# A change to a kernel

A Trainium2 kernel in raw Bass. Each change is traced through the code before it is run; then its result is given, and at the end why.

## The kernel

This version passes the check below. Parts that the changes do not touch are left out, as marked.

~~~python
import math
from contextlib import ExitStack
import concourse.bass as bass
from concourse import mybir
def audio_tower(nc, t, out):
    f32 = mybir.dt.float32
    f32r = mybir.dt.float32r
    ALU = mybir.AluOpType
    ACT = mybir.ActivationFunctionType
    AX = mybir.AxisListType.X
    B, L, D = out.shape
    CB = 4
    NCH = B // CB
    NP = NCH // 2
    CT = CB * L
    TOK = B * L
    G = L + 1
    NS = 16
    NE = 6
    HID = 512
    HT = HID // D
# ... lines 22 to 28 left out
    LG0 = 400
    TS = 128
    NTILE = (TOK + NE * (TS - 1)) // TS
    NTILE += NTILE % 2
    NTHR = -(-TOK // TS)
    SCALE = float(D // HEADS) ** -0.5
    EPS = 1e-5
# ... lines 36 to 45 left out
    with ctx:
        def sb(name, shape, dt=f32):
            return ctx.enter_context(nc.sbuf_tensor("s_" + name, shape, dt))
        def sem(name):
            return ctx.enter_context(nc.semaphore(name))
        xfm = sb("xfm", [128, TOK])
        xnfm = sb("xnfm", [128, TOK])
        H = sb("H", [L, B, D])
        cols = sb("cols", [128, NCOL])
        rows = sb("rows", [128, 4, D])
        ident = sb("ident", [128, 128])
# ... lines 57 to 63 left out
        stat = sb("stat", [L, 2, CB, 6])
        mv = sb("mv", [L, 2, CB, 2])
        rstd = sb("rstd", [L, 2, CB])
        rstd2 = sb("rstd2", [L, 2, CB])
        pa = sb("pa", [L, 2, CB])
        mhalf = sb("mhalf", [L, CB])
        xs = sb("xs", [L, 2, CB, D])
# ... lines 71 to 74 left out
        A_neg = sb("A_neg", [128, NS])
        A_c = sb("A_c", [128, NS])
        gate = sb("gate", [L, B])
        slot = sb("slot", [L, B], mybir.dt.uint32)
# ... lines 79 to 86 stand in the diff
        def take(*shape, parts=128):
            n = 1
            for s in shape:
                n *= s
            view = R[0:parts, taken[0]:taken[0] + n]
            taken[0] += n
            assert taken[0] <= R_COLS
            if len(shape) > 1:
                ax = "abcd"[:len(shape)]
                view = view.rearrange("p (" + " ".join(ax) + ") -> p " + " ".join(ax),
                                      **{x: s for x, s in zip(ax, shape)})
            return view
        def bank(b, parts=128, n=CT):
# ... lines 100 to 111 left out
        def wait_apart(eng, s, value):
            eng.wait_ge(s, value)
            eng.sem_inc(apart, 1)
        class Tally:
            def __init__(self, eng, s):
                self.eng, self.sem, self.base, self.n = eng, s, 0, 0
            def add(self, ins):
                self.n += 1
                return ins.then_inc(self.sem, 1)
            def wait(self, apart=False):
                (wait_apart(self.eng, self.sem, self.base + self.n) if apart
                 else self.eng.wait_ge(self.sem, self.base + self.n))
            def loop(self, trips, per):
                start = self.base + self.n
                with self.eng.Fori(0, trips) as i:
                    self.base, self.n = start + i * per, 0
                    yield i
                    assert self.n == per, (self.n, per)
                self.base, self.n = start + trips * per, 0
        def stage_end(eng, k):
            eng.drain().then_inc(stage_done, 1)
            eng.wait_ge(stage_done, 4 * k)
        def fm(tile, c):
            return tile[:, bass.ds(c * CT, CT)]
        def seqs(tile, c):
            return tile[:, bass.ds(c * CB, CB), :]
        def col(name, k=0):
            return cols[:, at[name] + k:at[name] + k + 1]
        class Norm:
            def __init__(self, tag, n):
                self.n = n
                self.var_ready = sem(tag + "_var_ready")
                self.rstd_ready = sem(tag + "_rstd_ready")
                self.xs_ready = sem(tag + "_xs_ready")
# ... lines 146 to 151 stand in the diff
            step.wait(True)
            for j in range(CB):
                ins = dve.bn_aggr(mv[:, u, j, :], stat[:, u, j, :])
            ins.then_inc(nm.var_ready, 1)
        def norm_pool(pool, nm, step, u, c, ready, two):
            step.add(pool.tensor_scalar(pa[:, u, :], mv[:, u, :, 1], 1.0, EPS, ALU.mult, ALU.add))
            step.wait()
            last = pool.tensor_tensor(rstd[:, u, :], pa[:, u, :], mhalf[:, :], ALU.pow)
            if two:
                step.add(last)
                step.wait()
                step.add(pool.tensor_tensor(pa[:, u, :], rstd[:, u, :], rstd[:, u, :], ALU.mult))
                step.wait()
                step.add(pool.tensor_tensor(pa[:, u, :], pa[:, u, :], mv[:, u, :, 1], ALU.mult))
                step.wait(True)
                step.add(pool.tensor_scalar(pa[:, u, :], pa[:, u, :], 1.0, EPS, ALU.mult, ALU.add))
                step.wait()
# ... lines 169 to 181 stand in the diff
            if keep is None:
                wait_apart(act, nm.xT_ready, nm.n * (c + 1))
            for j in range(CB):
# ... lines 185 to 191 stand in the diff
                if w:
                    pe.wait_ge(nm.xs1_ready, c + 3)
                else:
                    pe.wait_ge(nm.xs_ready, c + 1)
                pe.wait_ge(nm.xT_free, nm.n * c + w + 1)
# ... lines 197 to 199 left out
                ins.then_inc(nm.xT_ready, 1)
        def norm_copies(act, nm, u, c, banks, scale=None, bias=None, dst=xfm, hi=None):
            for w in range(nm.n):
                wait_apart(act, nm.xT_ready, 2 * nm.n + nm.n * c + w + 1)
# ... lines 204 to 211 left out
                ins.then_inc(nm.xT_free, 1)
        fresh()
        w_emb = take(4, 2, D)
        xg = take(2, 4, CB * G)
# ... lines 216 to 223 stand in the diff
        mv0 = take(2, CB, 2, parts=L)
        rstd0 = take(2, CB, parts=L)
# ... lines 226 to 238 left out
        NPAIR = NS // 2
# ... lines 240 to 264 left out
        lg = take(B, NE, parts=L)
        nC = Norm("c", 1)
        hm_mm = sem("hm_mm")
        sig_ready = sem("sig_ready")
        hm_free = sem("hm_free")
        cF_ready = sem("cF_ready")
# ... lines 271 to 278 stand in the diff
        r3 = take(B, parts=L)
# ... lines 280 to 308 stand in the diff
        xt_ready = [sem("xt_ready0"), sem("xt_ready1")]
        xT_mm = sem("xT_mm")
# ... lines 311 to 315 left out
        o_mm = sem("o_mm")
        ot_ready = sem("ot_ready")
# ... lines 318 to 323 stand in the diff
        W_AT = R_COLS - B * D - W_COLS
        taken[0] = W_AT
# ... lines 326 to 392 left out
        def _(sp):
            sp.dma_start(w_emb, t["w_emb"]).then_inc(w_emb_ready, 16)
            for u in range(2):
                sp.dma_start(xg[:, u], t["xg"][u]).then_inc(xg_ready[u], 16)
            sp.dma_start(cols[:, :], t["cols"]).then_inc(cols_ready, 16)
            sp.dma_start(ident[:, :], t["ident"]).then_inc(wload, 16)
            sp.dma_start(rows[:, :, :], t["rows"]).then_inc(wload, 16)
            sp.dma_start(wprep[:, 0:3, :], t["w_full"]).then_inc(wload, 16)
            sp.dma_start(wprep[0:64, 3, :], t["key_WT"]).then_inc(wload, 16)
            sp.dma_start(wprep[0:64, 4, 0:64], t["M_T"]).then_inc(wload, 16)
            sp.dma_start(wprep[0:64, 5, :], t["recall_W"]).then_inc(wload, 16)
            sp.dma_start(keyb[:, :], t["key_b"]).then_inc(wload, 16)
            sp.dma_start(smallw[:, 0:NE + NPART], t["smallw"]).then_inc(wload, 16)
            sp.dma_start(prio[:, :], t["prio"]).then_inc(wload, 16)
            with sp.Fori(1, NP) as i:
                for u in range(2):
# ... lines 409 to 434 stand in the diff
                    sp.dma_start(out[bass.ds((i * 2 + u) * CB, CB)].rearrange("b l d -> l b d"), fo[:, u])\
                        .then_inc(out_done[u], 16)
            for u in range(2):
                sp.wait_ge(out_done[u], 16 * (NP + 1))
        @block.gpsimd
        def _(pool):
# ... lines 441 to 449 stand in the diff
                    wait_apart(pool, nA0[0], i * 2 + u + 1)
                    step.add(pool.tensor_scalar(pa[:, u, :], mv0[:, u, :, 1], 1.0, EPS, ALU.mult, ALU.add))
                    step.wait()
                    pool.tensor_tensor(rstd0[:, u, :], pa[:, u, :], mhalf[:, :], ALU.pow).then_inc(nA0[1], 1)
            def rstd_stream(i):
                for u in range(2):
                    wait_apart(pool, nA.var_ready, i * 2 + u + 1)
# ... lines 457 to 466 left out
            for i in step.loop(NP - 1, step.n - before_0):
                rstd_embed(i + 1)
# ... lines 469 to 475 stand in the diff
            def add_state(n, u):
                wait_apart(pool, prod_ready, n + 1)
                pool.dma_start(Y[:, :], bufC[:, u], accum_op=ALU.add, max_dma_last_dim=TOK // 2 * 4)\
                    .then_inc(Y_added, 16)
                pool.wait_ge(Y_added, 16 * n + 16)
            with pool.Fori(0, NPAIR - 1) as i:
# ... lines 482 to 510 stand in the diff
            def add_experts(f, lo, hi, first_wait=None):
                for layer, e, j in FFN[lo:hi]:
                    if (layer, j) == (2, FT - 1):
# ... lines 514 to 518 left out
                        a3, t3 = (x.rearrange("p (j l) -> p j l", j=CB) for x in (facc, ftmp[:, e % 2]))
                        other = bb.rearrange("p (j o) -> p j o", o=1).to_broadcast([D, CB, L]) if e == 0 else a3
# ... lines 521 to 527 stand in the diff
                    pool.tensor_tensor(z[:, 1, 0:NPART], euler, z[:, 0, 0:NPART], ALU.pow).then_inc(rt_exp, 1)
                if att:
# ... lines 530 to 537 stand in the diff
                    add_experts(f, 0, 17, c - 1 if out else None)
                if att:
                    for o in range(1, K):
                        wait_apart(pool, pb_free, c * K + o + 1)
                        pool.tensor_tensor(pv[:, u], pv[:, u], pv_t[:, o % 2], ALU.add).then_inc(pv_add, 1)
                        if o < K - 1:
                            wait_apart(pool, pv_add, c * (K - 1) + o)
                    if ffn:
                        add_experts(f, 17, 27)
                    wait_apart(pool, nF.var_ready, c + 1)
# ... lines 548 to 561 stand in the diff
            pool_chunk(NCH - 2, 0)
            pool_chunk(NCH - 1, 1, nxt=False)
            pool_chunk(NCH, 0, att=False)
            stage_end(pool, 5)
        @block.scalar
        def _(act):
            act.wait_ge(cols_ready, 16)
            act.activation(A_pos[:, :], cols[:, at["A_log"]:at["A_log"] + NS], ACT.Exp).then_inc(prep_act, 1)
            act.sem_inc(y_fm_ready, 2)
            act.sem_inc(nA.xT_free, 2)
            def load_table(func, k):
                act.activation(unused[:, k:k + 1], ident[:, 0:1], func)
# ... lines 574 to 584 left out
            act.sem_inc(nA.xs1_ready, 2)
# ... lines 586 to 620 left out
            def silus(i, first=False):
                for u in range(2):
                    n = i * 2 + u
                    act.wait_ge(B_free, n + 1)
                    for h in range(NH):
                        wait_apart(act, bc_mm, n * 2 * NH + h + 1)
                        act.activation(group(bufB, u, h), psum[:, h * HB:(h + 1) * HB, 0:CT], ACT.Silu,
                                       bias=cols[:, bass.ds(n + at["B_b"], 1)], scale=1.0,
# ... lines 629 to 631 left out
                    for h in range(NH):
                        wait_apart(act, bc_mm, n * 2 * NH + NH + h + 1)
                        act.activation(group(bufC, u, h), psum[:, h * HB:(h + 1) * HB, 0:CT], ACT.Silu,
                                       bias=cols[:, bass.ds(n + at["C_b"], 1)], scale=1.0).then_inc(bc_free, 1)
# ... lines 636 to 647 left out
            act.sem_inc(nC.xT_free, 2)
            def gates(i):
                for u in range(2):
                    act.wait_ge(hm_mm, i * 2 + u + 1)
                    act.wait_ge(hm_free, i * 2 + u + 1)
                    act.activation(sig[:, u], bank(2 + u), ACT.Sigmoid, bias=col("gate_b"), scale=1.0)\
# ... lines 654 to 660 stand in the diff
            act.sem_inc(nC.xs1_ready, 2)
            gates(0)
            gates(1)
            with act.Fori(1, NP - 1) as i:
                gates(i + 1)
# ... lines 666 to 674 stand in the diff
                act.wait_ge(hT_mm, t + 1)
                act.wait_ge(h_mm, t + 3)
                act.activation(hid[:, u], psum[:, 2 + u, 0:HID], ACT.Gelu).then_inc(hid_ready, 1)
            def rows_out(t, u, stored=None):
                if stored is not None:
                    act.wait_ge(ot_stored[u], stored)
                act.wait_ge(o_mm, t + 3)
                act.activation(ot[:, u], psum[:, 6 + u, 0:D], ACT.Copy).then_inc(ot_ready, 1)
# ... lines 683 to 694 left out
            act.sem_inc(nE.xT_free, 2)
# ... lines 696 to 698 left out
            act.sem_inc(nF.xT_free, 2)
            act.sem_inc(f_free, 2)
            def gelus(f, lo, hi):
                for layer, e, j in FFN[lo:hi]:
                    if layer == 1:
# ... lines 704 to 707 left out
                        act.activation(fh[0:kk, e % 3, j], bank(j % 2 if e % 2 == 0 else (j + 1) % 2, kk), ACT.Gelu,
                                       bias=col("b1", 2 * e + j) if j < 2 else b1b[:, e:e + 1], scale=1.0)\
                            .then_inc(f_free, 1)
            def act_chunk(c, u, att=True, ffn=True, nxt=True):
                f = c - 1
                if att:
                    for k, b in enumerate((6, 7, 3)):
                        act.wait_ge(qkv_mm, c * 3 + k + 1)
                        act.activation(qkv[:, u, k], bank(b), ACT.Identity,
                                       bias=qb if k == 0 else col("qkv_b", k),
                                       scale=SCALE if k == 0 else 1.0).then_inc(qkv_ready, 1)
# ... lines 719 to 752 left out
        def _(dve):
# ... lines 754 to 816 left out
            before_1 = step.n
# ... lines 818 to 900 left out
            dve.sem_inc(hm_free, 2)
            dve.sem_inc(cT_free, 2)
            dve.sem_inc(lg_free, 2)
            def memory_read(i):
                for u in range(2):
                    c = i * 2 + u
                    dve.wait_ge(sig_ready, c + 1)
                    dve.wait_ge(cT_ready, c + 1)
                    step.add(dve.scalar_tensor_tensor(cF[:, u], bank(u), mem_b[:, 0:1], sig[:, u], ALU.add, ALU.mult))
                    step.wait()
                    dve.sem_inc(hm_free, 1)
                    dve.tensor_tensor(cF[:, u], cF[:, u], fm(Y, c), ALU.add).then_inc(cF_ready, 1)
            def onto_stream(i):
                for u in range(2):
                    c = i * 2 + u
                    dve.wait_ge(cT_ready, c + 3)
# ... lines 917 to 967 stand in the diff
            step.wait()
            tt(r1, r1, r4, ALU.mult)
            tt(r3, r3, r4, ALU.mult)
            tt(r3, r3, r1, ALU.add)
            step.add(dve.tensor_scalar(r3, r3, 1e-9, None, ALU.add))
            step.wait()
# ... lines 974 to 1013 stand in the diff
                dve.wait_ge(hT_mm, t + 3)
                dve.tensor_copy(hidT[:, u].rearrange("p j t -> p (j t)"), psum[:, 4 + u, 0:HID]).then_inc(hidT_ready, 1)
# ... lines 1016 to 1021 left out
            hidden_copy(NTILE - 2, 0)
# ... lines 1023 to 1029 stand in the diff
                step.add(dve.tensor_tensor(seqs(H, c), seqs(H, c), seqs(OG, c), ALU.add))
                step.wait(True)
                norm_stats(dve, nE, step, seqs(H, c), u)
            def normed_e(c, u):
                dve.wait_ge(nE.rstd_ready, c + 1)
                norm_apply(dve, nE, u, c)
            dve.sem_inc(fo_free, 2)
            dve.sem_inc(facc_add, 2)
            for u in range(2):
                dve.sem_inc(out_done[u], 16)
# ... lines 1040 to 1185 left out
            before_1 = step.n
# ... lines 1187 to 1196 left out
        def _(pe):
# ... lines 1198 to 1220 left out
            def to_fm(nm, i, banks):
                for u in range(2):
                    norm_transposes(pe, nm, u, i * 2 + u, banks)
# ... lines 1224 to 1279 left out
            pe.sem_inc(cT_ready, 2)
            pe.sem_inc(nC.xT_ready, 2)
            def read_memory(i):
                for u in range(2):
                    c = i * 2 + u
                    pe.wait_ge(hm_free, c + 1)
                    pe.matmul(bank(u), w_mem[:, :], fm(Y, c), start=True, stop=True)
                    pe.matmul(bank(2 + u), wprep[:, 2, :], fm(Y, c), start=True, stop=True).then_inc(hm_mm, 1)
            def memory_tm(i):
                for u in range(2):
                    c = i * 2 + u
                    pe.wait_ge(cF_ready, c + 1)
                    pe.wait_ge(cT_free, c + 1)
                    for j in range(CB):
                        ins = pe.transpose(bank_tm(4 + u)[:, j, :], cF[:, u, j * L:(j + 1) * L], ident[:, :])
                    ins.then_inc(cT_ready, 1)
            def logits(i):
                for u in range(2):
                    c = i * 2 + u
                    pe.wait_ge(nC.xT_free, 2 + c + 1)
                    pe.wait_ge(lg_free, c + 1)
                    for j in range(CB):
                        ins = pe.matmul(psum[0:L, 6 + u, LG0 + j * NE:LG0 + (j + 1) * NE],
                                        lgx[:, u, j * L:(j + 1) * L], smallw[:, 0:NE], start=True, stop=True)
                    ins.then_inc(lg_mm, 1)
            pe.sem_inc(lg_mm, 2)
# ... lines 1306 to 1328 stand in the diff
                if keep:
                    pe.reg_mov(e_old[u], e_new[u])
                pe.reg_load(e_new[u], tile_e[0:1, bass.ds(t, 1)])
# ... lines 1332 to 1343 left out
            def layer2(t, u, e):
                pe.wait_ge(hidT_ready, t + 1)
                pe.wait_ge(ot_ready, t + 1)
                for j in range(HT):
# ... lines 1348 to 1354 stand in the diff
                layer1(t, u, expert(e_new[u]))
                if more:
# ... lines 1357 to 1378 left out
            pe.sem_inc(nE.xT_ready, 2)
# ... lines 1380 to 1383 left out
            def ffn(f, lo, hi):
# ... lines 1385 to 1495 left out
def kernel(**inp):
# ... lines 1497 to 1500 left out
    B, S, C = a["x"].shape
    L = (S - 16) // 8 + 1
    G, D, CB, NS, NE, K, HEADS = L + 1, 128, 4, 16, 6, 7, 16
    f = np.float32
    def c_(x):
        return np.ascontiguousarray(x)
# ... lines 1507 to 1529 left out
    t["smallw"] = c_(np.concatenate([a["L0_ffn_w_gating"], a["L1_ffn_router_w"].T], axis=1))
    t["prio"] = c_(np.broadcast_to(np.arange(16, 0, -1).astype(f)[None], (128, 16)))
# ... lines 1532 to 1541 stand in the diff
    cw = a["L0_attn_C_W"].reshape(D, D, NS).transpose(2, 0, 1)
    t["wBC"] = c_(np.stack([bw, cw], axis=2).reshape(NS // 2, 2, D, 2, D).transpose(0, 2, 1, 3, 4))
    t["w1"] = c_(a["L0_ffn_w1"].transpose(1, 0, 2))
# ... lines 1545 to 1563 left out
    parts = [(6,), (5, 1), (4, 2), (4, 1, 1), (3, 3), (3, 2, 1), (3, 1, 1, 1), (2, 2, 2), (2, 2, 1, 1),
             (2, 1, 1, 1, 1), (1, 1, 1, 1, 1, 1)]
# ... lines 1566 to 1578 left out
~~~

## The check

Each version is built for the chip and then run in the instruction-level simulator with its race detector on. The run must end, and the outputs must be finite and agree with the reference within bounds. A version can fail by a data race, a semaphore race, a deadlock, NaN or inf, wrong values, a read of memory that it has not written, or a refusal by the build. The simulator fills memory that was never written with NaN and refuses most reads of bytes that still belong to an earlier tile.

## Change 1, to the kernel above

~~~diff
--- before.py
+++ after.py
@@ -79,8 +79,12 @@
         R_COLS = 10 * TOK + 1
         R = sb("R", [128, R_COLS])
         psum = ctx.enter_context(nc.psum_tensor("psum", [128, 8, 512], f32))
-        x_sorted = nc.dram_tensor("x_sorted", (NTILE * TS, D), f32, kind="Internal").ap()
-        y_sorted = nc.dram_tensor("y_sorted", (NTILE * TS, D), f32, kind="Internal").ap()
+        XD = D + 4
+        RX = TOK + TS
+        EMPTY = NE // 2 * RX
+        XROWS = EMPTY + (NTILE - TOK // TS) * TS
+        x_sorted = nc.dram_tensor("x_sorted", (XROWS, XD), f32, kind="Internal").ap()
+        y_rows = nc.dram_tensor("y_rows", (TOK + XROWS, D), f32, kind="Internal").ap()
         taken = [0]
         def fresh():
             taken[0] = 0
@@ -146,6 +150,7 @@
                 self.xs1_ready = sem(tag + "_xs1_ready")
                 self.xT_ready = sem(tag + "_xT_ready")
                 self.xT_free = sem(tag + "_xT_free")
+                self.rstd, self.rstd2 = rstd, rstd2
         def norm_stats(dve, nm, step, src, u):
             for j in range(CB):
                 step.add(dve.bn_stats(stat[:, u, j, :], src[:, j, :]))
@@ -169,13 +174,21 @@
                 wait_apart(pool, nm.xs1_ready, c + 1)
                 last = pool.tensor_tensor(rstd2[:, u, :], pa[:, u, :], mhalf[:, :], ALU.pow)
             last.then_inc(ready, 1)
+        def norm_args(dve, step, u):
+            var = mv[:, u, :, 1]
+            step.add(dve.tensor_scalar(pa2[:, u, 0, :], var, EPS, None, ALU.add))
+            step.add(dve.tensor_scalar(pa2[:, u, 1, :], var, 1.0 + EPS, EPS * EPS, ALU.mult, ALU.add))
+            step.wait(True)
+            step.add(dve.reciprocal(inv2, pa2[:, u, 0, :]))
+            step.wait()
+            return dve.tensor_tensor(pa2[:, u, 1, :], pa2[:, u, 1, :], inv2, ALU.mult)
         def norm_apply(dve, nm, u, c, two=False):
             dve.wait_ge(nm.xT_ready, nm.n * (c + 1))
             if two:
                 dve.wait_ge(nm.xs1_ready, c + 1)
             for j in range(CB):
                 ins = dve.tensor_scalar(xs[:, u, j, :], H[:, bass.ds(c * CB + j, 1), :].rearrange("p a d -> p (a d)"),
-                                        mv[:, u, j, 0:1], rstd[:, u, j:j + 1], ALU.subtract, ALU.mult)
+                                        mv[:, u, j, 0:1], nm.rstd[:, u, j:j + 1], ALU.subtract, ALU.mult)
             ins.then_inc(nm.xs_ready, 1)
         def norm_second(act, nm, u, c, keep=None):
             wait_apart(act, nm.xs_ready, c + 1)
@@ -185,7 +198,7 @@
                 dst = xs1[:, u, j, :]
                 if keep is not None:
                     dst = keep[:, bass.ds(c * CB + j, 1), :].rearrange("p a d -> p (a d)")
-                ins = act.activation(dst, xs[:, u, j, :], ACT.Identity, scale=rstd2[:, u, j:j + 1], bias=0.0)
+                ins = act.activation(dst, xs[:, u, j, :], ACT.Identity, scale=nm.rstd2[:, u, j:j + 1], bias=0.0)
             ins.then_inc(nm.xs1_ready, 1)
         def norm_transposes(pe, nm, u, c, banks):
             for w in range(nm.n):
@@ -216,8 +229,7 @@
         y_fm = take(2, CT)
         yn = take(2, CB, D, parts=L)
         xs1 = take(2, CB, D, parts=L)
-        zeros = take(NTILE * D)
-        zeros_ready, fill_done = sem("zeros_ready"), sem("fill_done")
+        fill_done = sem("fill_done")
         nA = Norm("a", 2)
         nA0 = sem("a_var0_ready"), sem("a_rstd0_ready")
         stat0 = take(2, CB, 6, parts=L)
@@ -271,8 +283,13 @@
         cT_ready = sem("cT_ready")
         cT_free = sem("cT_free")
         lg_mm, lg_free = sem("lg_mm"), sem("lg_free")
+        BP = 2 * CB
+        pa2 = take(2, 2, CB, parts=L)
+        rs2 = take(2, 2, CB, parts=L)
+        mhalf2 = take(2, CB, parts=L)
+        inv2 = take(CB, parts=L)
+        nC.rstd, nC.rstd2 = rs2[:, :, 0], rs2[:, :, 1]
         ex = take(B, NE, parts=L)
-        oh = take(B, NE, parts=L)
         cand = take(B, NE, parts=L)
         r1 = take(B, parts=L)
         r2 = take(B, parts=L)
@@ -280,29 +297,39 @@
         r4 = take(B, parts=L)
         prio = sb("prio", [128, 16])
         rt_a, rt_b = sem("rt_a"), sem("rt_b")
-        ohE = take(NE, B, parts=L)
-        cum = take(NE, B, parts=L)
-        rest = take(NE, B, parts=L)
+        ohE = take(NP, NE, BP, parts=L)
+        ohS = take(NE, BP, parts=L)
+        cum = take(NP, NE, BP, parts=L)
+        rank = take(NE, BP, parts=L)
+        rest = take(NE, BP, parts=L)
         before = take(L, parts=L)
         ones = take(L, parts=L)
-        thr = take(NTHR, parts=L)
-        tile_no = take(NTILE, parts=L)
-        row_n = take(NE, parts=L)
-        over = take(NE, NTHR, parts=L)
-        n_tiles = take(NE, parts=L)
-        start = take(NE, parts=L)
-        base = take(NE, parts=L)
-        t_cmp = take(NTILE, NE - 1, parts=L)
-        t_exp = take(NTILE, parts=L)
-        tile_e = sb("tile_e", [L, NTILE], mybir.dt.int32)
-        cnt_mm, cnt_dve, slot_ready = sem("cnt_mm"), sem("cnt_dve"), sem("slot_ready")
+        sign = take(NE, parts=L)
+        first_n = take(NE, parts=L)
+        token = take(B, XD - D, parts=L)
+        thr = take(NE, NTHR, parts=1)
+        tile_no = take(NTILE, parts=1)
+        tile_at = take(NTILE, NE, parts=1)
+        tile_rest = take(NTILE, parts=1)
+        over = take(NE, NTHR, parts=1)
+        n_tiles = take(NE, parts=1)
+        start = take(1 + NE, parts=1)
+        shift = take(NE, parts=1)
+        t_cmp = take(NTILE, NE + 1, parts=1)
+        t_oh = take(NTILE, NE, parts=1)
+        t_exp = take(NTILE, parts=1)
+        t_off = take(NTILE, parts=1)
+        tile_x = take(NTILE, parts=1).bitcast(mybir.dt.int32)
+        ids = take(NTILE).bitcast(mybir.dt.uint32)
+        tile_e = sb("tile_e", [1, NTILE], mybir.dt.int32)
+        rt_const, token_ready, ones_ready = sem("rt_const"), sem("token_ready"), sem("ones_ready")
+        cnt_mm, cum_ready, cnt_read = sem("cnt_mm"), sem("cum_ready"), sem("cnt_read")
+        tile_ready, slot_ready, id_ready = sem("tile_ready"), sem("slot_ready"), sem("id_ready")
         w1 = take(NE, HID)
         w2 = take(NE, HT, D)
-        XN = take(B, D, parts=L)
-        xt = take(2, D)
+        XN = take(B, XD, parts=L)
+        xt = take(2, XD)
         xeT = take(2, TS)
-        hid = take(2, HID)
-        hidT = take(2, HT, TS)
         ot = take(2, D)
         w12_ready = sem("w12_ready")
         scat_done = sem("scat_done")
@@ -318,6 +345,10 @@
         ot_stored = [sem("ot_stored0"), sem("ot_stored1")]
         og_ready = [sem("og_ready0"), sem("og_ready1")]
         d_end = taken[0]
+        fresh()
+        hid = take(2, HID)
+        hidT = take(2, HT, TS)
+        assert taken[0] <= 6 * CT
         taken[0] = R_COLS - B * D
         OG = take(B, D, parts=L)
         W_COLS = 3 * D + D + K * OH + K * D + OH + CT + NE * FF + 3 * NE * D + NE + D + NE + NE * D
@@ -409,26 +440,45 @@
                     sp.wait_ge(y_mm, i * 2 + u + 1)
                     sp.dma_start(xg[:, u], t["xg"][bass.ds(i * 2 + u, 1)].rearrange("a p j n -> (a p) j n"))\
                         .then_inc(xg_ready[u], 16)
-            with sp.Fori(0, NPAIR) as i:
+            def load_pair(i):
                 sp.wait_ge(w_split, i + 1)
                 sp.dma_start(wBC[:, :, :, :], t["wBC"][bass.ds(i, 1)].rearrange("a p u k d -> (a p) u k d"))\
                     .then_inc(wBC_ready, 16)
+            load_pair(0)
+            load_pair(1)
+            sp.dma_start(x_sorted.rearrange("(p a) d -> p (a d)", p=128),
+                         t["x_init"].rearrange("(p a) d -> p (a d)", p=128)).then_inc(fill_done, 16)
+            with sp.Fori(2, NPAIR) as i:
+                load_pair(i)
             sp.wait_ge(stage_done, 4 * 2)
+            for dst, name in ((token, "token"), (before, "before"), (first_n, "first_n"),
+                              (rest, "rest"), (sign, "sign"), (thr, "thr"), (tile_no, "tile_no"),
+                              (tile_at, "tile_at"), (tile_rest, "tile_rest")):
+                sp.dma_start(dst, t[name]).then_inc(rt_const, 16)
             sp.dma_start(w1, t["w1"]).then_inc(w12_ready, 16)
             sp.dma_start(w2, t["w2"]).then_inc(w12_ready, 16)
-            for dst, name in ((before, "before"), (thr, "thr"), (tile_no, "tile_no"), (rest, "rest")):
-                sp.dma_start(dst, t[name]).then_inc(w12_ready, 16)
             for dst, name in ((w_qkv, "w_qkv"), (w_proj, "w_proj"), (sel, "sel"), (spread, "spread"),
                               (rpb_w, "rpb_w"), (posc, "posc")):
                 sp.dma_start(dst, t[name]).then_inc(wE_ready, 16)
             for dst, name in ((v1, "v1"), (v2, "v2"), (v2b, "v2b"), (b1b, "b1b"), (b2, "b2"), (pw, "pw"),
                               (pwb, "pwb")):
                 sp.dma_start(dst, t[name]).then_inc(wF_ready, 16)
+            sp.wait_ge(tile_ready, 2)
+            x_at = [sp.alloc_register("x_at0"), sp.alloc_register("x_at1")]
             sp.wait_ge(scat_done, 16 * B)
             with sp.Fori(0, NTILE // 2) as i:
                 for u in range(2):
-                    sp.wait_ge(xT_mm, i * 2 + u + 1)
-                    sp.dma_start(xt[:, u], x_sorted[bass.ds((i * 2 + u) * TS, TS)]).then_inc(xt_ready[u], 16)
+                    sp.reg_load(x_at[u], tile_x[0:1, bass.ds(i * 2 + u, 1)])
+                    sp.wait_ge(id_ready, i * 2 + u + 1)
+                    sp.dma_start(xt[:, u], x_sorted[bass.ds(sp.snap(x_at[u], min_val=0, max_val=XROWS - TS), TS)])\
+                        .then_inc(xt_ready[u], 16)
+            for u in range(2):
+                sp.wait_ge(ot_stored[u], 16 * (NTILE // 2))
+            for c in range(NCH):
+                if c >= 2:
+                    sp.wait_ge(og_ready[c % 2], 16 * (c // 2))
+                sp.dma_start(seqs(OG, c), y_rows[c * CT:(c + 1) * CT].rearrange("(b l) d -> l b d", l=L))\
+                    .then_inc(og_ready[c % 2], 16)
             with sp.Fori(0, NP) as i:
                 for u in range(2):
                     sp.wait_ge(out_ready, i * 2 + u + 1)
@@ -441,9 +491,6 @@
             step = Tally(pool, pool_step)
             step.add(pool.memset(mhalf[:, :], -0.5))
             step.wait()
-            pool.memset(zeros, 0.0).then_inc(zeros_ready, 1)
-            pool.wait_ge(zeros_ready, 1)
-            pool.dma_start(x_sorted.rearrange("(p a) d -> p (a d)", p=128), zeros).then_inc(fill_done, 16)
             step.wait(True)
             def rstd_embed(i):
                 for u in range(2):
@@ -469,7 +516,6 @@
                 rstd_stream(i + 1)
                 split_x(i)
             split_x(NP - 1)
-            pool.wait_ge(fill_done, 16)
             stage_end(pool, 1)
             pool.memset(Y[:, :], 0.0).then_inc(Y_zero, 1)
             pool.wait_ge(Y_zero, 1)
@@ -482,29 +528,42 @@
                 for u in range(2):
                     add_state(i * 2 + u, u)
             stage_end(pool, 2)
-            for i in step.loop(NP, 2 * 5):
-                for u in range(2):
-                    wait_apart(pool, nC.var_ready, i * 2 + u + 1)
-                    norm_pool(pool, nC, step, u, i * 2 + u, nC.rstd_ready, True)
+            def rstd_c(c):
+                pool.wait_ge(nC.var_ready, c + 1)
+                wait_apart(pool, nC.xs1_ready, c + 1)
+                pool.tensor_tensor(rs2[:, c % 2], pa2[:, c % 2], mhalf2, ALU.pow).then_inc(nC.rstd_ready, 1)
+            def scatter(i, lo, hi):
+                for b in range(i * BP + lo, i * BP + hi):
+                    pool.indirect_dma_start(x_sorted, bass.IndirectOffsetOnAxis(ap=slot[:, b:b + 1], axis=0),
+                                            XN[:, b, :], None).then_inc(scat_done, 16)
+            step.add(pool.memset(mhalf2, -0.5))
+            step.wait(True)
+            pool.wait_ge(rt_const, 9 * 16)
+            pool.tensor_copy(XN[:, :, D:XD], token).then_inc(token_ready, 1)
+            pool.wait_ge(token_ready, 1)
+            pool.wait_ge(fill_done, 16)
+            for c in range(4):
+                rstd_c(c)
+            for i in range(NP):
+                pool.wait_ge(nC.xs1_ready, 2 + 2 * i + 2)
+                pool.wait_ge(slot_ready, i + 1)
+                if i < NP - 2:
+                    scatter(i, 0, 1)
+                    rstd_c(2 * i + 4)
+                    scatter(i, 1, 2)
+                    rstd_c(2 * i + 5)
+                    scatter(i, 2, BP)
+                else:
+                    scatter(i, 0, BP)
             stage_end(pool, 3)
-            pool.wait_ge(slot_ready, 1)
-            for b in range(B):
-                pool.indirect_dma_start(x_sorted, bass.IndirectOffsetOnAxis(ap=slot[:, b:b + 1], axis=0),
-                                        XN[:, b, :], None).then_inc(scat_done, 16)
-            with pool.Fori(0, NTILE // 2) as i:
-                for u in range(2):
-                    wait_apart(pool, ot_ready, i * 2 + u + 3)
-                    pool.dma_start(y_sorted[bass.ds((i * 2 + u) * TS, TS)], ot[:, u]).then_inc(ot_stored[u], 16)
+            for n in range(NTILE):
+                pool.wait_ge(id_ready, 2 + n + 1)
+                pool.wait_ge(ot_ready, n + 3)
+                pool.indirect_dma_start(y_rows, bass.IndirectOffsetOnAxis(ap=ids[:, n:n + 1], axis=0),
+                                        ot[:, n % 2], None).then_inc(ot_stored[n % 2], 16)
             for u in range(2):
                 pool.wait_ge(ot_stored[u], 16 * (NTILE // 2))
             stage_end(pool, 4)
-            def gather(c):
-                if c >= 2:
-                    pool.wait_ge(og_ready[c % 2], 16 * CB * (c // 2))
-                for b in range(c * CB, (c + 1) * CB):
-                    pool.indirect_dma_start(OG[:, b, :], None, y_sorted,
-                                            bass.IndirectOffsetOnAxis(ap=slot[:, b:b + 1], axis=0))\
-                        .then_inc(og_ready[c % 2], 16)
             def rstd_e(c, u):
                 wait_apart(pool, nE.var_ready, c + 1)
                 norm_pool(pool, nE, step, u, c, nE.rstd_ready, False)
@@ -521,7 +580,7 @@
                         pool.tensor_tensor(a3, t3, other, ALU.add).then_inc(facc_add, 1)
             step.add(pool.memset(euler, math.e))
             step.wait(True)
-            def pool_chunk(c, u, att=True, ffn=True, out=True, nxt=True, gathers=()):
+            def pool_chunk(c, u, att=True, ffn=True, out=True, nxt=True):
                 f = c - 1
                 if ffn:
                     pool.wait_ge(rt_max, f + 1)
@@ -530,8 +589,6 @@
                     wait_apart(pool, nE.xs_ready, c + 1)
                     h = seqs(H, c)
                     pool.tensor_tensor(h, h, rows[0:L, 2:3, :].to_broadcast([L, CB, D]), ALU.add).then_inc(bias_added, 1)
-                for g in gathers:
-                    gather(g)
                 if att and nxt:
                     rstd_e(c + 1, 1 - u)
                 if ffn:
@@ -548,14 +605,10 @@
                     norm_pool(pool, nF, step, u, c, nF.rstd_ready, False)
                 if ffn:
                     add_experts(f, 27 if att else 17, NF)
-            gather(0)
-            gather(1)
             rstd_e(0, 0)
-            gather(2)
-            gather(3)
-            pool_chunk(0, 0, ffn=False, out=False, gathers=(4, 5))
+            pool_chunk(0, 0, ffn=False, out=False)
             before_1 = step.n
-            pool_chunk(1, 1, out=False, gathers=(6, 7))
+            pool_chunk(1, 1, out=False)
             for i in step.loop(NP - 2, 2 * (step.n - before_1)):
                 for u in range(2):
                     pool_chunk(i * 2 + 2 + u, u)
@@ -654,7 +707,7 @@
                         .then_inc(sig_ready, 1)
             def logits_in(i):
                 for u in range(2):
-                    norm_second(act, nC, u, i * 2 + u, XN)
+                    norm_second(act, nC, u, i * 2 + u, XN[:, :, 0:D])
                 for u in range(2):
                     act.wait_ge(lg_mm, i * 2 + u + 1)
                     norm_copies(act, nC, u, i * 2 + u, (6, 7), dst=lgx)
@@ -666,9 +719,10 @@
                 logits_in(i - 1)
             logits_in(NP - 2)
             logits_in(NP - 1)
-            stage_end(act, 3)
             act.wait_ge(rt_a, 1)
             act.activation(ex, lg, ACT.Exp).then_inc(rt_b, 1)
+            load_table(ACT.Gelu, 0)
+            stage_end(act, 3)
             act.sem_inc(hid_ready, 2)
             act.sem_inc(ot_ready, 2)
             def gelu(t, u):
@@ -917,51 +971,109 @@
                     step.add(dve.tensor_tensor(seqs(H, c), bank_tm(4 + u), seqs(H, c), ALU.add))
                     step.wait()
                     dve.sem_inc(cT_free, 1)
-                    norm_stats(dve, nC, step, seqs(H, c), u)
+                    for j in range(CB):
+                        step.add(dve.bn_stats(stat[:, u, j, :], seqs(H, c)[:, j, :]))
+                    step.wait(True)
+                    for j in range(CB):
+                        step.add(dve.bn_aggr(mv[:, u, j, :], stat[:, u, j, :]))
+                    step.wait(True)
+                    norm_args(dve, step, u).then_inc(nC.var_ready, 1)
             def normed(i):
                 for u in range(2):
                     dve.wait_ge(nC.rstd_ready, i * 2 + u + 1)
                     norm_apply(dve, nC, u, i * 2 + u, True)
-            def logits_tm(i):
-                for u in range(2):
-                    c = i * 2 + u
-                    dve.wait_ge(lg_mm, c + 3)
-                    dve.tensor_copy(lg[:, bass.ds(c * CB, CB), :],
-                                    psum[0:L, 6 + u, LG0:LG0 + CB * NE].rearrange("p (j e) -> p j e", j=CB))\
-                        .then_inc(lg_free, 1)
+            def by_seq(x, n=BP):
+                return x.rearrange("p (b o) -> p b o", o=1).to_broadcast([L, n, NE])
+            def by_expert(x):
+                return x.rearrange("p (e o) -> p e o", o=1).to_broadcast([L, NE, BP])
+            def tt(o, a, b, op):
+                step.add(dve.tensor_tensor(o, a, b, op))
+                step.wait()
+            order = prio[0:L, 0:NE].rearrange("p (o e) -> p o e", o=1)
+            def choose(i):
+                at8 = bass.ds(i * BP, BP)
+                lg8, c8, m1, m3 = lg[:, at8, :], cand[:, at8, :], r1[:, at8], r3[:, at8]
+                oh8, cum8 = (x[:, bass.ds(i, 1)].rearrange("p a e k -> p (a e) k") for x in (ohE, cum))
+                dve.wait_ge(lg_mm, i * 2 + 4)
+                step.add(dve.tensor_copy(lg8.rearrange("p (u j) e -> p u (j e)", u=2),
+                                         psum[0:L, 6:8, LG0:LG0 + CB * NE]))
+                step.wait()
+                dve.sem_inc(lg_free, 2)
+                step.add(dve.tensor_reduce(m1, lg8, AX, ALU.max))
+                step.wait()
+                tt(c8, lg8, by_seq(m1), ALU.is_equal)
+                tt(c8, c8, order.to_broadcast([L, BP, NE]), ALU.mult)
+                step.add(dve.tensor_reduce(m3, c8, AX, ALU.max))
+                step.wait()
+                tt(oh8.rearrange("p e k -> p k e"), c8, by_seq(m3), ALU.is_equal)
+                dve.tensor_tensor_scan(cum8.rearrange("p e k -> p (e k)"), rest.rearrange("p e k -> p (e k)"),
+                                       oh8.rearrange("p e k -> p (e k)"), 0.0, ALU.mult, ALU.add).then_inc(cum_ready, 1)
+                step.add(dve.tensor_tensor(ohS, oh8, by_expert(sign), ALU.mult))
+            def place(i):
+                cum8 = cum[:, bass.ds(i, 1)].rearrange("p a e k -> p (a e) k")
+                dve.wait_ge(cum_ready, i + 1)
+                dve.wait_ge(cnt_mm, i + 1)
+                dve.tensor_tensor(rank, cum8, by_expert(psum[0:L, 0, LG0:LG0 + NE]), ALU.add).then_inc(cnt_read, 1)
+                dve.wait_ge(cnt_read, i + 1)
+                step.wait()
+                tt(rank, rank, ohS, ALU.mult)
+                step.add(dve.tensor_reduce(r2[:, 0:BP], rank.rearrange("p e k -> p k e"), AX, ALU.add))
+                step.wait()
+                dve.tensor_copy(slot[:, bass.ds(i * BP, BP)], r2[:, 0:BP]).then_inc(slot_ready, 1)
+            def per_tile(x, n=NE):
+                return x.rearrange("p (o e) -> p o e", o=1).to_broadcast([1, NTILE, n])
             memory_read(0)
             onto_stream(0)
-            before_1 = step.n
             memory_read(1)
             normed(0)
             onto_stream(1)
-            for i in step.loop(NP - 2, step.n - before_1):
-                memory_read(i + 2)
-                logits_tm(i)
-                normed(i + 1)
-                onto_stream(i + 2)
-            logits_tm(NP - 2)
+            step.add(dve.memset(ones, 1.0))
+            step.add(dve.memset(start[:, 0:1], 0.0))
+            step.wait()
+            dve.sem_inc(ones_ready, 1)
+            dve.wait_ge(rt_const, 9 * 16)
+            before_1 = step.n
+            memory_read(2)
+            choose(0)
+            normed(1)
+            place(0)
+            onto_stream(2)
+            for i in step.loop(NP - 3, step.n - before_1):
+                memory_read(i + 3)
+                choose(i + 1)
+                normed(i + 2)
+                place(i + 1)
+                onto_stream(i + 3)
+            choose(NP - 2)
             normed(NP - 1)
-            logits_tm(NP - 1)
-            stage_end(dve, 3)
-            def per_e(x):
-                return x.rearrange("p (b o) -> p b o", o=1).to_broadcast([L, B, NE])
-            def tt(o, a, b, op):
-                step.add(dve.tensor_tensor(o, a, b, op))
-                step.wait()
-            step.add(dve.tensor_reduce(r1, lg, AX, ALU.max))
+            place(NP - 2)
+            choose(NP - 1)
+            place(NP - 1)
+            dve.wait_ge(cnt_mm, NP + 1)
+            tt(over, psum[0:1, 0, LG0:LG0 + NE].rearrange("p (e o) -> p e o", o=1).to_broadcast([1, NE, NTHR]),
+               thr, ALU.is_gt)
+            step.add(dve.tensor_reduce(n_tiles, over, AX, ALU.add))
             step.wait()
-            dve.tensor_tensor(lg, lg, per_e(r1), ALU.subtract).then_inc(rt_a, 1)
+            step.add(dve.tensor_tensor_scan(start[:, 1:1 + NE], ones[0:1, 0:NE], n_tiles, 0.0, ALU.mult, ALU.add))
+            step.wait()
+            step.add(dve.tensor_tensor(shift, sign[0:1], start[:, 0:NE], ALU.mult))
+            tt(t_cmp, tile_no.rearrange("p (t o) -> p t o", o=1).to_broadcast([1, NTILE, NE + 1]),
+               per_tile(start, NE + 1), ALU.is_ge)
+            step.add(dve.tensor_reduce(t_exp, t_cmp[:, :, 1:NE], AX, ALU.add))
+            step.add(dve.tensor_tensor(t_oh, t_cmp[:, :, 0:NE], t_cmp[:, :, 1:NE + 1], ALU.subtract))
+            step.add(dve.scalar_tensor_tensor(tile_at, per_tile(shift), -float(TS), tile_at, ALU.mult, ALU.add))
+            step.wait()
+            dve.tensor_copy(tile_e[:, :], t_exp).then_inc(tile_ready, 1)
+            tt(t_oh, t_oh, tile_at, ALU.mult)
+            step.add(dve.tensor_reduce(t_off, t_oh, AX, ALU.add))
+            step.wait()
+            dve.tensor_tensor(tile_x, t_off, tile_rest, ALU.add).then_inc(tile_ready, 1)
+            dve.tensor_tensor(lg, lg, by_seq(r1, B), ALU.subtract).then_inc(rt_a, 1)
             dve.wait_ge(rt_b, 1)
             step.add(dve.tensor_reduce(r2, ex, AX, ALU.add))
             step.add(dve.tensor_reduce(r1, ex, AX, ALU.max))
-            step.wait()
-            tt(oh, ex, per_e(r1), ALU.is_equal)
-            tt(cand, oh, prio[0:L, 0:NE].rearrange("p (o e) -> p o e", o=1).to_broadcast([L, B, NE]), ALU.mult)
-            step.add(dve.tensor_reduce(r3, cand, AX, ALU.max))
-            step.wait()
-            tt(oh, cand, per_e(r3), ALU.is_equal)
-            tt(cand, ex, oh, ALU.mult)
+            tt(cand.rearrange("p (i k) e -> p i k e", i=NP), ex.rearrange("p (i k) e -> p i k e", i=NP),
+               ohE.rearrange("p i e k -> p i k e"), ALU.mult)
             tt(cand, ex, cand, ALU.subtract)
             step.add(dve.tensor_reduce(r3, cand, AX, ALU.max))
             step.add(dve.reciprocal(r4, r2))
@@ -974,40 +1086,12 @@
             step.add(dve.reciprocal(r3, r3))
             step.wait()
             tt(gate[:, :], r1, r3, ALU.mult)
-            def per_b(x):
-                return x.rearrange("p (e o) -> p e o", o=1).to_broadcast([L, NE, B])
-            dve.wait_ge(w12_ready, 6 * 16)
-            step.add(dve.memset(ones, 1.0))
-            step.add(dve.tensor_copy(ohE, oh.rearrange("p b e -> p e b")))
-            step.wait()
-            step.add(dve.tensor_tensor_scan(cum.rearrange("p e b -> p (e b)"), rest.rearrange("p e b -> p (e b)"),
-                                            ohE.rearrange("p e b -> p (e b)"), 0.0, ALU.mult, ALU.add))
-            step.wait()
-            dve.tensor_copy(row_n, cum[:, :, B - 1]).then_inc(cnt_dve, 1)
-            dve.wait_ge(cnt_mm, 1)
-            n_all = psum[0:L, 1, 0:NE]
-            tt(over, n_all.rearrange("p (e o) -> p e o", o=1).to_broadcast([L, NE, NTHR]),
-               thr.rearrange("p (o k) -> p o k", o=1).to_broadcast([L, NE, NTHR]), ALU.is_gt)
-            step.add(dve.tensor_reduce(n_tiles, over, AX, ALU.add))
-            step.wait()
-            step.add(dve.tensor_tensor_scan(start, ones[:, 0:NE], n_tiles, 0.0, ALU.mult, ALU.add))
-            step.wait()
-            tt(start, start, n_tiles, ALU.subtract)
-            step.add(dve.scalar_tensor_tensor(base, start, float(TS), psum[0:L, 0, 0:NE], ALU.mult, ALU.add))
-            step.wait()
-            tt(cum, cum, per_b(base), ALU.add)
-            tt(cum, cum, ohE, ALU.mult)
-            step.add(dve.tensor_reduce(r2, cum.rearrange("p e b -> p b e"), AX, ALU.add))
-            step.wait()
-            dve.tensor_scalar(slot[:, :], r2, -1.0, None, ALU.add).then_inc(slot_ready, 1)
-            tt(t_cmp, tile_no.rearrange("p (t o) -> p t o", o=1).to_broadcast([L, NTILE, NE - 1]),
-               start[:, 1:NE].rearrange("p (o e) -> p o e", o=1).to_broadcast([L, NTILE, NE - 1]), ALU.is_ge)
-            step.add(dve.tensor_reduce(t_exp, t_cmp, AX, ALU.add))
-            step.wait()
-            dve.tensor_copy(tile_e[:, :], t_exp).then_inc(cnt_dve, 1)
+            stage_end(dve, 3)
+            dve.sem_inc(id_ready, 2)
             def tile_in(t, u):
+                dve.wait_ge(xT_mm, t + 3)
+                dve.tensor_copy(ids[:, bass.ds(t, 1)], xt[:, u, D:D + 1]).then_inc(id_ready, 1)
                 dve.wait_ge(h_mm, t + 1)
-                dve.wait_ge(xT_mm, t + 3)
                 dve.tensor_scalar(xeT[:, u], psum[:, u, 0:TS], col("ffn_gamma"), None, ALU.mult).then_inc(xeT_ready, 1)
             def hidden_copy(t, u):
                 dve.wait_ge(o_mm, t + 1)
@@ -1023,7 +1107,7 @@
             hidden_copy(NTILE - 1, 1)
             stage_end(dve, 4)
             def first_experts(c, u):
-                dve.wait_ge(og_ready[u], 8 * CB * (c - u) + 16 * CB)
+                dve.wait_ge(og_ready[u], 8 * (c - u) + 16)
                 g = gate[:, bass.ds(c * CB, CB)].rearrange("p (j o) -> p j o", o=1).to_broadcast([L, CB, D])
                 step.add(dve.tensor_tensor(seqs(OG, c), seqs(OG, c), g, ALU.mult))
                 step.wait()
@@ -1306,23 +1390,38 @@
             read_memory(0)
             memory_tm(0)
             read_memory(1)
-            with pe.Fori(1, NP - 1) as i:
-                memory_tm(i)
-                read_memory(i + 1)
-                to_fm(nC, i - 1, (6, 7))
-                logits(i - 1)
-            memory_tm(NP - 1)
-            to_fm(nC, NP - 2, (6, 7))
-            logits(NP - 2)
-            to_fm(nC, NP - 1, (6, 7))
-            logits(NP - 1)
+            def counts(i, total=False):
+                n = psum[0:L, 0, LG0:LG0 + NE]
+                if not total:
+                    pe.wait_ge(cum_ready, i + 1)
+                if i:
+                    pe.wait_ge(cnt_read, i)
+                pe.matmul(n, ones, first_n, start=True, stop=False)
+                for k in range(i):
+                    ins = pe.matmul(n, ones, cum[:, k, :, BP - 1], start=False, stop=(total and k == i - 1))
+                if not total:
+                    ins = pe.matmul(n, before, cum[:, i, :, BP - 1], start=False, stop=True)
+                ins.then_inc(cnt_mm, 1)
+            memory_tm(1)
+            read_memory(2)
+            to_fm(nC, 0, (6, 7))
+            logits(0)
+            pe.wait_ge(rt_const, 9 * 16)
+            pe.wait_ge(ones_ready, 1)
+            for i in range(NP):
+                if i + 2 < NP:
+                    memory_tm(i + 2)
+                if i + 3 < NP:
+                    read_memory(i + 3)
+                counts(i)
+                if i + 1 < NP:
+                    to_fm(nC, i + 1, (6, 7))
+                    logits(i + 1)
+            counts(NP, True)
             stage_end(pe, 3)
-            pe.wait_ge(cnt_dve, 1)
-            pe.matmul(psum[0:L, 0, 0:NE], before, row_n, start=True, stop=True)
-            pe.matmul(psum[0:L, 1, 0:NE], ones, row_n, start=True, stop=True).then_inc(cnt_mm, 1)
             def tile_in(t, u):
                 pe.wait_ge(xt_ready[u], 8 * (t - u) + 16)
-                pe.transpose(psum[:, u, 0:TS], xt[:, u], ident[:, :]).then_inc(xT_mm, 1)
+                pe.transpose(psum[:, u, 0:TS], xt[:, u, 0:D], ident[:, :]).then_inc(xT_mm, 1)
             e_new = [pe.alloc_register("e_new0"), pe.alloc_register("e_new1")]
             e_old = [pe.alloc_register("e_old0"), pe.alloc_register("e_old1")]
             def next_expert(t, u, keep=True):
@@ -1348,7 +1447,7 @@
                     ins = pe.matmul(psum[:, 6 + u, 0:D], hidT[:, u, j], w2[:, bass.ds(e, 1), j].rearrange("p a d -> p (a d)"),
                                     start=(j == 0), stop=(j == HT - 1))
                 ins.then_inc(o_mm, 1)
-            pe.wait_ge(cnt_dve, 2)
+            pe.wait_ge(tile_ready, 2)
             for s in (xT_mm, h_mm, hT_mm, o_mm):
                 pe.sem_inc(s, 2)
             def moe_step(t, u, more=True):
@@ -1532,10 +1631,28 @@
     TOK = B * L
     NTILE = (TOK + NE * 127) // 128
     NTILE += NTILE % 2
+    NTHR = -(-TOK // 128)
+    RX = TOK + 128
+    spare = NTILE - TOK // 128
+    XROWS = NE // 2 * RX + spare * 128
+    t["x_init"] = np.zeros((XROWS, D + 4), f)
+    t["x_init"][:, D] = TOK + np.arange(XROWS)
+    empty = NE // 2 * RX + 128 * np.maximum(np.arange(NTILE) - TOK // 128, 0)
+    t["token"] = np.zeros((L, B, 4), f)
+    t["token"][:, :, 0] = np.arange(B)[None] * L + np.arange(L)[:, None]
+    s = np.where(np.arange(NE) % 2 == 0, 1, -1)
+    low = np.arange(NE) // 2 * RX
+    first_n = np.where(s > 0, low - 1, -(low + RX)).astype(f)
     t["before"] = np.triu(np.ones((L, L), f), 1)
-    t["thr"] = c_(np.broadcast_to(128 * np.arange(-(-TOK // 128)).astype(f)[None], (L, -(-TOK // 128))))
-    t["tile_no"] = c_(np.broadcast_to(np.arange(NTILE).astype(f)[None], (L, NTILE)))
-    rest = np.ones((L, NE, B), f)
+    t["first_n"] = np.zeros((L, NE), f)
+    t["first_n"][0] = first_n
+    t["sign"] = c_(np.broadcast_to(s.astype(f)[None], (L, NE)))
+    t["thr"] = (first_n[:, None] + 128 * np.arange(NTHR)[None]).astype(f)[None]
+    t["tile_no"] = np.arange(NTILE).astype(f)[None]
+    t["tile_at"] = (np.where(s > 0, low, low + RX - 128)[None] - empty[:, None]
+                    + 128 * s[None] * np.arange(NTILE)[:, None]).astype(f)[None]
+    t["tile_rest"] = empty.astype(f)[None]
+    rest = np.ones((L, NE, 8), f)
     rest[:, :, 0] = 0
     t["rest"] = rest
     bw = a["L0_attn_B_W"].reshape(D, D, NS).transpose(2, 0, 1)
~~~

### Trace

1. The hunks, in order.
- DRAM: `x_sorted` becomes `(XROWS, XD)`. `y_sorted` becomes `y_rows`.
- Norm: it gains `rstd`/`rstd2` attributes, `norm_args` and `nm.rstd`.
- Takes: `zeros` goes. `pa2`, `rs2`, `mhalf2`, `inv2`, `ohE`, `cum`, `rank`, `token`, `thr`, `tile_*` and `ids` appear or change shape. `XN` and `xt` widen to 132 columns.
- `hid`/`hidT` move to offset 0 of `R` under `assert taken[0] <= 6 * CT`.
- SP: the pair loads are split, `x_init` is copied into `x_sorted`, nine constants go on `rt_const`, `w12_ready` gets two DMAs, `xt` loads use `tile_x`, and `OG` loads are added.
- Pool: the zero fill and gathers go; the scatters move into stage 3, and `rstd_c` and indirect stores to `y_rows` come.
- ACT: the exp moves before stage 3 ends, and a Gelu preload is added.
- DVE: `choose`, `place` and the tile plan. PE: `counts`, and a wait on `tile_ready`. Host: new tables.

2. Sizes. The former gathers cover chunks 0 to 7, each once, so NCH = 8, NP = 4, B = 32, TOK = 32·L. L is not printed, so bounds are needed. Logits sit at `LG0 = 400` of banks 6 and 7, beside copies of CT columns, which points to CT = 4·L at most 400 and L at most 100.

3. Lower bound on L. Before the change the stage tiles hold 3072 (w1) + 3072 (w2) + 4096 (XN) + 256 + 256 + 1024 + 1024 + 256 = 13056 columns. `OG` is 4096. `W_COLS` has 384+128+896+2304+768+140 = 4620 plus CT, 8·OH and 6·FF. With FT = 3, FF is above 256, so 6·FF is at least 1542. The W tiles load while w1/w2 are live, so they must be disjoint. Even without routing tiles, 13056+4096+6162 = 23314 must fit 10·TOK+1 = 320·L+1, which excludes L = 63 and pushes L to about 86 or more once routing tiles and the CT-sized tiles are added.

4. Does `assert taken[0] <= 6 * CT` hold? `hid` is 1024 and `hidT` 1024, total 2048. It needs CT at least 342, so L at least 86. Inside the range of step 3 it holds.

5. Does the new fill view divide? `x_sorted.rearrange("(p a) d -> p (a d)", p=128)` needs XROWS to be a multiple of 128. Formerly the rows were `NTILE * TS`, always a multiple. Now XROWS = 3·(TOK+128) + 128·k, so 3·32·L = 96·L must divide by 128, which means L must be a multiple of 4. The host gives `L = (S - 16) // 8 + 1`. For S a multiple of 16 that is S/8 − 1, an odd number. S = 800 gives L = 99, CT = 396, CB·G = 400, which equals `LG0`. Then TOK = 3168, RX = 3296, EMPTY = 9888, NTILE = 3930//128 = 30, XROWS = 9888+6·128 = 10656, and 10656/128 = 83.25. S = 768 gives L = 95 and TOK = 3040; 3·3168 = 9504, also no multiple. Both `x_sorted` and `t["x_init"]` take this view, so the rearrangement cannot be formed. Only an L such as 88, 92, 96 or 100 would escape.

6. Row ranges. Even experts fill from `low`, odd ones down from `low + RX - 1`. The pair leaves a gap of at least 128 rows, and one tile overruns at most 127, so no tile reaches the partner's tokens. Unused rows carry the id TOK + row, which stays inside TOK + XROWS. Integers stay far below 2^24.

7. `rt_const`: nine DMAs, and Pool, DVE and PE each wait for 144, the full sum. Pool waits `fill_done` 16 before the first scatter. SP waits `scat_done` 16·32 before it reads. These orders close.

8. `counts(i)` writes bank 0 at LG0. For i = 0 it waits `cum_ready` 1; for i = 1 it waits `cnt_read` 1, raised by the DVE read. The bank's `first_mm` clears bits, not data. The Trainium skill's PSUM page says data outside the output stay, and `read_memory`'s group in that bank is a single matmul, complete by queue order. DVE reading `bank(0)` for chunk 4 precedes the `cum_ready` increments on the same queue with `hm_free` between, so the numbers stand. `read_memory(3)` precedes `counts(0)` and itself waits on `hm_free`.

9. `ids` and `xt`: `id_ready` starts at 2. DVE copies column D after `xT_mm` t+3, and SP reloads slot u for tile t after `id_ready` t+1, the copy of tile t−2. Pool stores after 2+n+1, the copy of tile n. Consistent.

10. `w12_ready`: who waits for w1 and w2 now? The only printed wait, `dve.wait_ge(w12_ready, 6 * 16)`, is removed, and `pe.wait_ge(tile_ready, 2)` descends from `rt_const`, which does not cover w1/w2. These are later DMAs, and the Trainium skill's DMA page says issue order does not order completion. If no left-out PE line waits and no other wait covers these loads, layer 1 reads w1 unordered; if a left-out line waits for 96, only 32 ever come. The left-out layer-1 lines do not show which. This would be met after the build.

11. `OG` loads: SP waits both `ot_stored` at 16·15 first, and `og_ready` per parity climbs 16 each, matching `8 * (c - u) + 16` at c = 0 (16) and c = 7 (24+... with u = 1: 64). It closes.

12. Weighing. The fill view that does not divide is met first, while the kernel is built, for every L that a natural S gives. The missing w1/w2 wait is a second fault behind it. The uncertainty is the unprinted L. The forecast is a refusal at the build.

Verdict before the run: the build refuses it (chance of passing: 17 in 100).

### Result

The version passed the check.

## Why change 1 passed

A near version failed with a data race:

~~~text
RaceCondition: Single-core race (core 0)
WRITE(y_rows) without proper synchronization with prior op WRITE(y_rows) that updates ot_stored0 to 224, but this WRITE only waited on ot_stored0 >= 208. Both are SDMA packets (numbered per (queue, engine) ring, over the whole run, in the order their producers registered them): prior is packet #72 on SWDGE queue 0 (qPoolDynamic) engine 0; current is packet #73 on SWDGE queue 0 (qPoolDynamic) engine 0: same ring (engine 0), but no packet from #72 up to (not including) #73 carries DMB or WB, and a bit on the later packet itself orders nothing before it. Remedy: DMB or WB on the earlier packet (o [cut]
[cut]
~~~

From that version to this one (the hunks that bear on the fault; 3 others are left out):

~~~diff
--- before.py
+++ after.py
@@ -83,5 +83,5 @@
         RX = TOK + TS
         EMPTY = NE // 2 * RX
-        XROWS = EMPTY + TS
+        XROWS = EMPTY + (NTILE - TOK // TS) * TS
         x_sorted = nc.dram_tensor("x_sorted", (XROWS, XD), f32, kind="Internal").ap()
         y_rows = nc.dram_tensor("y_rows", (TOK + XROWS, D), f32, kind="Internal").ap()
@@ -311,4 +311,5 @@
         tile_no = take(NTILE, parts=1)
         tile_at = take(NTILE, NE, parts=1)
+        tile_rest = take(NTILE, parts=1)
         over = take(NE, NTHR, parts=1)
         n_tiles = take(NE, parts=1)
@@ -453,5 +454,5 @@
             for dst, name in ((token, "token"), (before, "before"), (first_n, "first_n"),
                               (rest, "rest"), (sign, "sign"), (thr, "thr"), (tile_no, "tile_no"),
-                              (tile_at, "tile_at")):
+                              (tile_at, "tile_at"), (tile_rest, "tile_rest")):
                 sp.dma_start(dst, t[name]).then_inc(rt_const, 16)
             sp.dma_start(w1, t["w1"]).then_inc(w12_ready, 16)
@@ -470,5 +471,5 @@
                     sp.reg_load(x_at[u], tile_x[0:1, bass.ds(i * 2 + u, 1)])
                     sp.wait_ge(id_ready, i * 2 + u + 1)
-                    sp.dma_start(xt[:, u], x_sorted[bass.ds(sp.snap(x_at[u], min_val=0, max_val=EMPTY), TS)])\
+                    sp.dma_start(xt[:, u], x_sorted[bass.ds(sp.snap(x_at[u], min_val=0, max_val=XROWS - TS), TS)])\
                         .then_inc(xt_ready[u], 16)
             for u in range(2):
@@ -1067,5 +1068,5 @@
             step.add(dve.tensor_reduce(t_off, t_oh, AX, ALU.add))
             step.wait()
-            dve.tensor_scalar(tile_x, t_off, float(EMPTY), None, ALU.add).then_inc(tile_ready, 1)
+            dve.tensor_tensor(tile_x, t_off, tile_rest, ALU.add).then_inc(tile_ready, 1)
             dve.tensor_tensor(lg, lg, by_seq(r1, B), ALU.subtract).then_inc(rt_a, 1)
             dve.wait_ge(rt_b, 1)
@@ -1633,6 +1634,9 @@
     NTHR = -(-TOK // 128)
     RX = TOK + 128
-    t["x_init"] = np.zeros((NE // 2 * RX + 128, D + 4), f)
-    t["x_init"][:, D] = TOK + np.arange(NE // 2 * RX + 128)
+    spare = NTILE - TOK // 128
+    XROWS = NE // 2 * RX + spare * 128
+    t["x_init"] = np.zeros((XROWS, D + 4), f)
+    t["x_init"][:, D] = TOK + np.arange(XROWS)
+    empty = NE // 2 * RX + 128 * np.maximum(np.arange(NTILE) - TOK // 128, 0)
     t["token"] = np.zeros((L, B, 4), f)
     t["token"][:, :, 0] = np.arange(B)[None] * L + np.arange(L)[:, None]
@@ -1646,6 +1650,7 @@
     t["thr"] = (first_n[:, None] + 128 * np.arange(NTHR)[None]).astype(f)[None]
     t["tile_no"] = np.arange(NTILE).astype(f)[None]
-    t["tile_at"] = (np.where(s > 0, low, low + RX - 128)[None] - NE // 2 * RX
+    t["tile_at"] = (np.where(s > 0, low, low + RX - 128)[None] - empty[:, None]
                     + 128 * s[None] * np.arange(NTILE)[:, None]).astype(f)[None]
+    t["tile_rest"] = empty.astype(f)[None]
     rest = np.ones((L, NE, 8), f)
     rest[:, :, 0] = 0
~~~

The place most easily broken is the unordered pair of stores to `y_rows`. Pool waits only for `id_ready` and `ot_ready` before each scatter, so successive tiles may be in flight together and are safe only if their ids differ.

In the near version every tile without an expert got `float(EMPTY)` as its start. All such tiles read the same TS rows of `x_sorted`, hence the same ids, and scattered to the same rows. The message fits: `ot_stored0` at 224 is the 14th store of slot 0, tile 26. The later write, which knew only of 208 (tile 24), is likely tile 27: its `ot_ready` wait follows tile 26's, whose slot needed tile 24's store.

Now the host's `empty` adds `128 * np.maximum(np.arange(NTILE) - TOK // 128, 0)`, and `tile_x` is `t_off` plus `tile_rest`. An empty tile's number is at least `TOK // TS`, so each has its own block. The last starts at XROWS - TS, the bound in `snap`. For used tiles, `tile_at` subtracts `empty` and `tile_rest` adds it back.

The rule, from the message and the DMA skill page: two DMA writes on one ring are not ordered without a wait on completion. Disjoint rows need none.

On a chip. No chip run of this version is shown, and a pass in the simulator leaves that open.

The trace in hindsight. Step 5 went wrong. It took "For S a multiple of 16" as given and called the view indivisible, though the printed code gives only `L = (S - 16) // 8 + 1`. With B = 32 the view needs L to be a multiple of 4, and step 5 itself lists 88, 92, 96 and 100 as fitting. The build passed, so L is such a number. Step 12 turned an unprinted shape into a refusal.

No step asked whether two scatters in flight can carry equal ids. Step 9 checked `ids` and `xt` only for the order of copies, reloads and stores. Step 6 checked overruns only against tokens, not against each other. They do not overlap here: with B = 32 and L a multiple of 4, TOK is a multiple of 128, so the whole tiles of a pair of experts never cover more than TOK + 128 = RX rows, and no dump id is shared.

Step 10 left the wait for `w1` and `w2` open, but step 12 called it a second fault. The passing version shows no such fault: the run reports no race on `w1` or `w2`. The wait that covers them is printed: PE's wait on `xt_ready` in `tile_in`, since the `xt` loads follow those of `w1` and `w2` on the same SP queue and use the same SDMA engines. Step 11 writes "24+..." for c = 7; the value is 8·6 + 16 = 64. Its 16·15 rests on the NTILE of 30 that step 5 found for the guessed L = 99; the code gives 16·(NTILE // 2), and NTILE is 28 for L = 88 or 92.

To carry over. When stores become scatters by ids and several are in flight, check that padding and empty tiles also get ids of their own, since distinct rows or a completion wait keep them apart. A shape that is not printed should not be fixed by a guess and then used to forecast a refusal.
